# A change to a kernel

A Trainium2 kernel in Tile. Each change is traced through the code before it is run; then its result is given, and at the end why.

## The inputs

From the reference program:

~~~python
kernel_name = 'mk_decoder_preln_d1_seqx_r8_3b52e6'
~~~

The reference program's inputs, by name, type and shape:

~~~text
x: float32 [16, 64, 256]
ctx_512: float32 [16, 64, 64]
L0_attn_wq_codes: float32 [256, 2048]
L0_attn_wq_scales: float32 [8, 2048]
L0_attn_bq: float32 [2048]
L0_attn_wk_codes: float32 [256, 2048]
L0_attn_wk_scales: float32 [8, 2048]
L0_attn_bk: float32 [2048]
L0_attn_wv_codes: float32 [256, 2048]
L0_attn_wv_scales: float32 [8, 2048]
L0_attn_bv: float32 [2048]
L0_attn_wo_codes: float32 [2048, 256]
L0_attn_wo_scales: float32 [64, 256]
L0_attn_bo: float32 [256]
L0_xattn_Wq: float32 [2048, 256]
L0_xattn_w_kc_q: float32 [16, 128, 192]
L0_xattn_w_kc_kv: float32 [16, 128, 64]
L0_xattn_W_qr: float32 [16, 192, 64]
L0_xattn_W_kr: float32 [16, 64, 64]
L0_xattn_Wo: float32 [256, 2048]
L0_ffn_Wg: float32 [16, 256]
L0_ffn_W1: float32 [16, 176, 256]
L0_ffn_W3: float32 [16, 176, 256]
L0_ffn_W2: float32 [16, 256, 176]
L0_ffn_Ws1: float32 [352, 256]
L0_ffn_Ws3: float32 [352, 256]
L0_ffn_Ws2: float32 [256, 352]
~~~

## The kernel

This version passes the check below. Parts that the changes do not touch are left out, as marked.

~~~python
from contextlib import ExitStack, contextmanager
import concourse.bass as bass
import concourse.tile as tile
from concourse import mybir
from concourse.masks import make_identity
from concourse._compat import with_exitstack
F32 = mybir.dt.float32
F32R = mybir.dt.float32r
U32 = mybir.dt.uint32
I32 = mybir.dt.int32
AF = mybir.ActivationFunctionType
ALU = mybir.AluOpType
AX = mybir.AxisListType
B, S, D = 16, 64, 256
NT = B * S
NI = NT // 128
NH, HD = 16, 128
GH = 2
NG = NH // GH
DC, DCQ, R = 64, 192, 64
HQ = DCQ // 2
NQ = NH // 4
E, INTER, NGRP, TOPK, TOPKG = 16, 176, 4, 4, 2
SLOTS = 384
SHI = 2 * INTER
# ... lines 26 to 32 stand in the diff
    (0, 0, 96, 0, 0, 0),
    (0, 96, 32, 1, 1, 0),
    (1, 0, 64, 0, 1, 32),
    (1, 64, 64, 1, 2, 0),
    (2, 0, 32, 0, 2, 64),
    (2, 32, 32, 1, 3, 0),
# ... lines 39 to 44 left out
def decoder_layer(ctx: ExitStack, tc: tile.TileContext, a: dict, out: bass.AP):
    nc = tc.nc
    PSUM = bass.MemoryType.PSUM
    const = ctx.enter_context(tc.tile_pool(name="const", bufs=1))
    acts = ctx.enter_context(tc.tile_pool(name="acts", bufs=1))
    small = ctx.enter_context(tc.tile_pool(name="small", bufs=3))
    dram = ctx.enter_context(tc.tile_pool(name="dram", bufs=1, space=bass.MemoryType.DRAM))
    ps_mm = ctx.enter_context(tc.tile_pool(name="ps_mm", bufs=4, space=PSUM))
    ps_at = ctx.enter_context(tc.tile_pool(name="ps_at", bufs=2, space=PSUM))
    ps_av = ctx.enter_context(tc.tile_pool(name="ps_av", bufs=2, space=PSUM))
    xw = ctx.enter_context(tc.tile_pool(name="xw", bufs=2))
    def mm_tile(rows=128, cols=512):
        return ps_mm.tile([128, 512], F32, tag="mm", name="mm")[:rows, :cols]
    def at_tile(shape):
        return ps_at.tile(shape, F32, tag="at", name="at")
# ... lines 60 to 62 left out
    def after(*instructions):
        with ExitStack() as order:
            for ins in instructions:
                order.enter_context(tc.issue_after(ins))
            yield
    def matmuls(ps, pairs):
        for n, (l, r) in enumerate(pairs):
            m = nc.tensor.matmul(ps, lhsT=l, rhs=r, start=(n == 0), stop=(n == len(pairs) - 1))
        return m.ins
    def three(left, right):
        return [(left[0], right[0]), (left[0], right[1]), (left[1], right[0])]
    def parts_of(src, hi, lo, eng=None):
        nc.scalar.copy(hi, src)
        return (eng or nc.vector).tensor_tensor(lo, src, hi, ALU.subtract).ins
    x_pairs = [acts.tile([128, 2, D], F32, tag=f"x{n}", name=f"x{n}") for n in range(NI // 2)]
    x = [t[:, i, :] for t in x_pairs for i in range(2)]
# ... lines 79 to 82 left out
    for n, eng in ((2, nc.sync), (3, nc.scalar)):
        eng.dma_start(
            out=x_pairs[n],
            in_=a["x"][n * 256 : n * 256 + 256, :].rearrange("(i p) d -> p i d", p=128),
        )
    ident = const.tile([128, 128], F32, tag="ident", name="ident")
    make_identity(nc, ident)
    idle = av_tile()
    for n in range(22):
        nc.tensor.transpose(idle[:, n % 4 * 128 : n % 4 * 128 + 128], ident, ident)
    half_power = const.tile([128, 4], F32, tag="half_power", name="half_power")
    nc.gpsimd.memset(half_power, -0.5)
    bqkv = const.tile([128, 3, NH], F32, tag="bqkv", name="bqkv")
    bo = const.tile([128, D], F32, tag="bo", name="bo")
# ... lines 97 to 110 stand in the diff
        xn_t = []
        order = ExitStack()
        for half in halves:
            mv = small.tile([128, 4, 2], F32, tag="ln_mv", name="ln_mv")
            for k in range(4):
                st = small.tile([128, 6], F32, tag="ln_st", name="ln_st")
                if which == 1 and half == 1 and k == 0:
                    order.enter_context(tc.issue_after(scaled[-1]))
# ... lines 119 to 121 left out
            variances.append(
                nc.vector.tensor_scalar(var, mv[:, :, 1], EPS, None, ALU.add).ins
            )
            rstd = small.tile([128, 4], F32, tag="ln_rstd", name="ln_rstd")
            rstds.append(nc.gpsimd.tensor_tensor(rstd, var, half_power, ALU.pow).ins)
            shift = small.tile([128, 4], F32, tag="ln_shift", name="ln_shift")
            with after(*lows[:1] if which == 1 else ()):
                shifts.append(
                    nc.vector.scalar_tensor_tensor(
                        shift, mv[:, :, 0], -1.0, rstd, ALU.mult, ALU.mult
                    ).ins
                )
            xn = []
            if which == 1 and half == 1:
                order.enter_context(tc.issue_after(lows[-1]))
            for k in range(4):
                t = rows[k] if rows else small.tile([128, D], F32, tag="ln_x", name="ln_x", bufs=4)
                if k % 2:
                    scaled.append(
                        nc.vector.tensor_scalar(
                            t, x[half * 4 + k], rstd[:, k : k + 1], shift[:, k : k + 1],
                            ALU.mult, ALU.add,
                        ).ins
                    )
                else:
                    norms.append(
                        nc.scalar.activation(
                            t, x[half * 4 + k], AF.Identity,
                            bias=shift[:, k : k + 1], scale=rstd[:, k : k + 1],
                        ).ins
                    )
                xn.append(t)
            parts = [
# ... lines 155 to 157 left out
            for c in range(2):
                ps = mm_tile() if which == 1 else av_tile()
                for k in range(4):
                    turned.append(
# ... lines 162 to 165 left out
                        ).ins
                    )
                highs.append(nc.scalar.copy(parts[0][:, c, :], ps).ins)
                lows.append(
                    nc.vector.tensor_tensor(
                        parts[1][:, c, :], ps, parts[0][:, c, :], ALU.subtract
                    ).ins
                )
            xn_t.append(parts)
            for last in (variances[-1], highs[-1]):
                order.enter_context(tc.issue_after(last))
# ... lines 177 to 183 stand in the diff
        others.append(sent)
    def behind(read, writes):
        for w in writes:
            tc.add_manual_dep(
                read,
                w.name,
                mybir.DependencyInfo(mybir.DependencyClass.Sync, mybir.DependencyReason.DATA),
# ... lines 191 to 208 stand in the diff
        nc.scalar.copy(w[0], t)
        for eng, cols in (
            (nc.vector, slice(0, W_UP)),
            (down_lo, slice(W_UP, W_COLS)),
        ):
            eng.tensor_tensor(w[1][:, cols], t[:, cols], w[0][:, cols], ALU.subtract)
        return w
    def expert_up(w, xs, n):
        ps = [mm_tile(cols=n) for _ in range(3)]
        return ps, [expert_up_part(k, w, xs, t) for k, t in enumerate(ps)][-1]
    def expert_up_part(k, w, xs, ps):
        pairs = []
        for c in range(2):
            cols = slice((c * 3 + k) * 128, (c * 3 + k + 1) * 128)
            pairs += three([p[:, cols] for p in w], [p[:, c, :] for p in xs])
        return matmuls(ps, pairs)
    def expert_output(ps, w, h_p, cols):
        w2 = [[p[:, W_UP + k * D : W_UP + (k + 1) * D] for p in w] for k in range(2)]
        h = [p[:, cols] for p in h_p]
        return matmuls(
            ps,
            [
                (h[0], w2[0][0]),
                (h[0], w2[0][1]),
                (h[1], w2[0][0]),
                (h[2], w2[1][0]),
                (h[2][:64], w2[1][1][:64]),
            ],
        )
    with ExitStack() as attn:
        soft = attn.enter_context(tc.tile_pool(name="soft", bufs=3))
        raw = attn.enter_context(tc.tile_pool(name="raw", bufs=1))
        xc = attn.enter_context(tc.tile_pool(name="xc", bufs=1))
        def softmax(sc, scale, eng=None):
            shape = [128, 8, S]
            m = small.tile([128, 8], F32, tag="sm_m", name="sm_m")
            nc.vector.tensor_reduce(m, sc, AX.X, ALU.max)
            p = soft.tile(shape, F32, tag="p", name="p")
            nc.vector.tensor_tensor(p, sc, m.unsqueeze(2).broadcast_to(shape), ALU.subtract)
            exps.append(nc.scalar.activation(p, p, AF.Exp, scale=scale).ins)
            s = small.tile([128, 8], F32, tag="sm_s", name="sm_s")
            nc.vector.tensor_reduce(s, p, AX.X, ALU.add)
            nc.vector.reciprocal(s, s)
            pn = soft.tile(shape, F32, tag="pn", name="pn")
# ... lines 253 to 258 left out
        def transposed(pn):
            ps = at_tile([128, 8, S])
            for n in range(4):
                last = nc.tensor.transpose(
# ... lines 263 to 278 left out
        def context_steps():
# ... lines 280 to 298 left out
            for half in range(2):
# ... lines 300 to 304 left out
                for n in range(2):
                    rows = slice(n * 64, n * 64 + 64)
# ... lines 307 to 311 left out
        def quad_steps(qd, weights, pool):
            hs = slice(4 * qd, 4 * qd + 4)
# ... lines 314 to 360 left out
            for tiles in ((0, 1), (2,)):
                ps = mm_tile().rearrange("p (t b n d) -> p t b n d", t=2, b=2, n=2)
                for t, row, n, blk, h, j in PIECES:
                    if t not in tiles:
                        continue
                    rows = slice(row, row + n)
# ... lines 367 to 374 left out
                for t, row, n, blk, h, j in PIECES:
                    if t in tiles:
                        rows = slice(row, row + n)
# ... lines 378 to 400 left out
        with tc.tile_pool(name="sw", bufs=2, side="right") as sw, tc.tile_pool(name="sa", bufs=2, side="right") as sa:
            loads, loaded, mults, adds = [], {}, {}, []
            def load_weights(gr, names):
                for n in names:
                    k = "qkvo".index(n)
                    code = sw.tile([128, 2, 256], F32, tag="code", name="code", bufs=3)
                    scale = sw.tile([128, 2, 256], F32, tag="scale", name="scale", bufs=3)
                    nc.sync.dma_start(out=code, in_=a["codes"][gr, :, k])
                    load = nc.sync.dma_start(
# ... lines 410 to 421 left out
            ws = {}
# ... lines 423 to 512 left out
            for h in range(NH + 3):
# ... lines 514 to 523 left out
                pt = transposed(pns.pop(h - 2)) if 0 <= h - 2 < NH else None
                if 0 <= h - 1 < NH:
                    pns[h - 1] = head_scores(qks.pop(h - 1))
                if h == 1:
                    multiply(gr + 1, "qkv", softened[-1])
                    for i in range(NI):
                        with after(mults["v"]):
                            adds.append(nc.gpsimd.tensor_tensor(x[i], x[i], bo, ALU.add).ins)
                if h < NH:
                    qks[h] = head_qk(ws[gr], h)
                if pt is not None:
                    os[h - 2] = head_values(vs[(h - 2) // GH], pt, h - 2)
                if h < NH and h % GH == 0:
                    vs[gr] = values_of(ws[gr])
                for _ in range(EARLY.get(h, 0)):
                    with tc.issue_after(adds[-1]):
                        next(early, None)
                if h >= 3 and (h - 3) % GH == GH - 1:
                    g = (h - 3) // GH
                    parts = ws.pop(g), [os.pop(g * GH + k) for k in range(GH)]
                    if g < NG - 1:
                        project(*parts)
                    else:
                        project(*parts, range(4))
                        xn_t2 = layernorm_t(2, (0,))
                        with tc.issue_after(variances[-1]):
                            project(*parts, range(4, NI))
                        for _ in early:
                            pass
        fs = ctx.enter_context(
            tc.tile_pool(name="fs", bufs=1, side="right", reuse_waits="tile")
        )
        normed = [None, None]
        upto = fs.tile([128, 128], F32, tag="upto", name="upto")
        ones = fs.tile([128, 128], F32, tag="ones", name="ones")
        first_slot = fs.tile([128, 4, E], F32, tag="first_slot", name="first_slot")
        carry = fs.tile([128, 4 * E], F32, tag="carry", name="carry")
        spill = fs.tile([128, TOPK, NI], F32, tag="spill", name="spill")
        wg_p = fs.tile([128, 2, 2, E], F32R, tag="wg_p", name="wg_p")
        ws2_p = [fs.tile([128, 3, D], F32R, tag=f"ws2{n}", name=f"ws2{n}") for n in range(2)]
        ws13_p = []
        logits = [fs.tile([128, 4, E], F32, tag=f"lg{h}", name=f"lg{h}") for h in range(2)]
# ... lines 566 to 571 stand in the diff
        before = fs.tile([128, NI + 1, E], F32, tag="before", name="before")
        def load_shared(raw_of):
            nc.sync.dma_start(out=upto, in_=a["upto"])
            nc.sync.dma_start(
                out=first_slot.rearrange("p i e -> p (i e)"),
# ... lines 577 to 580 left out
            nc.sync.dma_start(out=row_of, in_=a["row_of"])
# ... lines 582 to 591 left out
                nc.sync.dma_start(out=t, in_=a["Ws13"][:, n])
                parts_of(t, ws13_p[0][:, n], ws13_p[1][:, n])
            for k in range(3):
                n = min(128, SHI - k * 128)
                t = raw_of(2 + k // 2)[:n, k % 2, :D]
# ... lines 597 to 602 stand in the diff
        def best(vals, n, sel):
            m = sel.shape[2]
            top = fs.tile([128, 4, 8], F32, tag="top", name="top")
            left = fs.tile(list(vals.shape), F32, tag=f"left{m}", name=f"left{m}")
            for k in range(4):
# ... lines 608 to 611 left out
            nc.vector.tensor_tensor(sel, left[:, :, :m], vals[:, :, :m], ALU.not_equal)
        def choices(nth, sel):
            ch = fs.tile([128, TOPK, 4, E], F32, tag="ch", name="ch")
            for k in range(TOPK):
                nc.vector.scalar_tensor_tensor(
                    ch[:, k], nth, k + 1.0, sel, ALU.is_equal, ALU.mult
                )
            return ch
        def choose(half):
            ps = av_tile()[:, : 8 * E].rearrange("p (i n e) -> p i n e", i=4, n=2)
            for k in range(4):
                cols = slice(k * 128, (k + 1) * 128)
# ... lines 624 to 626 left out
                        (normed[half][n][:, c, cols], wg_p[:, c].rearrange("p n e -> p (n e)"))
                        for c in range(2)
                        for n in range(2)
                    ],
                )
# ... lines 632 to 637 stand in the diff
            nc.vector.memset(groups, -3 * BIG)
            nc.vector.tensor_reduce(groups[:, :, :NGRP], by_group, AX.X, ALU.max)
            limit = fs.tile([128, 4, NGRP], F32, tag="limit", name="limit")
            best(groups, TOPKG, limit)
            nc.vector.tensor_scalar(limit, limit, 2 * BIG, -BIG, ALU.mult, ALU.add)
            cand = fs.tile([128, 4, E + 4], F32, tag="cand", name="cand", bufs=2)
            nc.vector.memset(cand, -3 * BIG)
            nc.vector.tensor_tensor(
                cand[:, :, :E].rearrange("p i (g e) -> p i g e", e=per),
                by_group,
                limit.unsqueeze(3).broadcast_to([128, 4, NGRP, per]),
                ALU.min,
            )
            sel, nth = selected[half], places[half]
            best(cand, TOPK, sel)
            i0 = 4 * half
            for k in range(4):
                nc.vector.tensor_tensor(
                    before[:, i0 + k + 1, :], before[:, i0 + k, :], sel[:, k, :], ALU.add
                )
            ps = av_tile()[:, : 4 * E].rearrange("p (i e) -> p i e", e=E)
            nc.tensor.matmul(ps, lhsT=upto, rhs=sel, start=True, stop=False)
# ... lines 660 to 669 stand in the diff
                sel.rearrange("p i e -> p (i e)"),
                0.0,
# ... lines 672 to 687 stand in the diff
            nc.vector.scalar_tensor_tensor(slot, over[half], -FAR, slot, ALU.mult, ALU.add)
            ch = choices(nth, sel)
            of = fs.tile([128, TOPK, 4, E], F32, tag="of", name="of")
            nc.vector.tensor_tensor(
                of, ch, slot.unsqueeze(1).broadcast_to([128, TOPK, 4, E]), ALU.mult
            )
            nc.vector.tensor_reduce(slots[half], of, AX.X, ALU.add)
            to = targets[half]
            aimed = nc.vector.tensor_tensor(to, slots[half], spill[:, :, i0 : i0 + 4], ALU.max)
            return scored, placed.ins, aimed.ins
        def send(half, choices=range(TOPK)):
            to = targets[half]
            for k in choices:
                for i in range(4):
                    sent = nc.gpsimd.indirect_dma_start(
                        out=xd[: TOPK * NT + (E - 1 - k) * SLOTS],
                        out_offset=bass.IndirectOffsetOnAxis(ap=to[:, k, i : i + 1], axis=0),
                        in_=rows[half][i // 2][:, i % 2, :],
                        in_offset=None,
                    ).ins
                    side_by_side(sent, sent_rows)
                    sent_for[k].append(sent)
        def slots_are_short():
            ps = av_tile()[:, :E]
            nc.tensor.matmul(ps, lhsT=ones, rhs=before[:, NI, :], start=True, stop=True)
            most = fs.tile([128, 1], F32, tag="most", name="most")
            nc.vector.tensor_reduce(most, ps[:, : E - 1], AX.X, ALU.max)
            short = fs.tile([128, 1], I32, tag="short", name="short")
            nc.vector.tensor_scalar(short, most, SLOTS + 0.5, None, ALU.is_gt)
            return nc.values_load(short[:1], min_val=0, max_val=1)
        def weights_without_slot(half, p):
            w = over[half]
# ... lines 720 to 753 stand in the diff
            ps = []
            for w in range(2):
                t = mm_tile(rows=n)
                pairs = []
                for c in range(2):
# ... lines 759 to 764 left out
            silus.append(nc.scalar.activation(g, ps[0], AF.Silu).ins)
# ... lines 766 to 768 left out
            nc.scalar.copy(h, ps[1])
            return g, h
        def shared_hidden(k, g, up, pool, h_p=None):
            n = min(128, SHI - k * 128)
            h = pool.tile([128, 512], F32, tag=f"rt{k % 2}0", name="sgh")[:n]
            nc.vector.tensor_tensor(h, up, g, ALU.mult)
            h_p = [
                t[:n]
                for t in h_p
                or [
                    pool.tile([128, 512], F32R, tag=f"c_t{m}", name=f"sh{m}", bufs=4)
# ... lines 780 to 782 left out
            lows.append(parts_of(h, h_p[0], h_p[1]))
            return h_p
        def shared_output(half, hs):
            for k in range(4):
                ps = mm_tile(cols=D)
                cols = slice(k * 128, (k + 1) * 128)
                pairs = []
                for t, h_p in enumerate(hs):
                    n = min(128, SHI - t * 128)
                    pairs += three([p[:, cols] for p in h_p], [w[:n, t, :] for w in ws2_p])
                matmuls(ps, pairs)
                i = half * 4 + k
                nc.vector.tensor_tensor(x[i], ps, x[i], ALU.add)
# ... lines 796 to 804 stand in the diff
        ):
            def rope_table(t, k):
                return rope_q[:, t, k : k + 1, :].broadcast_to([128, 8, S])
            def rotated_queries(w_q, half, roped):
                for t in range(3):
                    m = []
                    for ab in range(2):
                        ps = mm_tile()
                        cols = slice(t * 128, (t + 1) * 128)
# ... lines 814 to 820 left out
                        ps3 = ps.rearrange("p (b s) -> p b s", s=S)
                        for k in range(2):
                            mt = xa.tile(
                                [128, 8, S], F32, tag=f"rt{ab}{k}", name=f"rt{ab}{k}"
                            )
                            nc.vector.tensor_tensor(mt, ps3, rope_table(t, 2 * ab + k), ALU.mult)
                            m.append(mt)
                    for ab, (one, two, op) in enumerate(
                        ((m[0], m[3], ALU.subtract), (m[2], m[1], ALU.add))
                    ):
                        r = xa.tile([128, 512], F32, tag=f"roped{t}{ab}", name=f"roped{t}{ab}", bufs=1)
                        nc.gpsimd.tensor_tensor(
                            r.rearrange("p (b s) -> p b s", s=S), one, two, op
# ... lines 834 to 836 left out
            def pair_queries(w_s, roped):
                ps = [mm_tile() for _ in range(2)]
                left = [4 if h in (1, 2) else 2 for h in range(4)]
                first = [True] * 4
                for t in range(3):
                    for ab in range(2):
                        for blk in range(2):
                            h = BLOCK_HEADS[t][blk]
                            left[h] -= 1
                            nc.tensor.matmul(
# ... lines 847 to 849 left out
                                start=first[h],
# ... lines 851 to 904 left out
            def dense_weights():
                parts = [
# ... lines 907 to 919 left out
            def dense_up(half, *order):
                ps = []
                for k in range(3):
                    ps.append(mm_tile())
                    with after(order[k]):
                        expert_up_part(k, w_last, normed[half], ps[k])
                g, up, g2, up2 = (
                    xa.tile([128, 512], F32, tag=f"roped{t}", name=f"dense{t}", bufs=1)
                    for t in ("00", "01", "20", "21")
                )
                silus.append(nc.scalar.activation(g, ps[0], AF.Silu).ins)
                nc.scalar.copy(up, ps[1])
                silus.append(nc.scalar.activation(g2[64:], ps[2][:64], AF.Silu).ins)
                nc.scalar.copy(up2[64:], ps[2][64:])
                return g, up, g2, up2
            def dense_gated(g, up, g2, up2):
                h_p = [
                    xa.tile([128, 512], F32R, tag=f"roped1{n}", name=f"dense1{n}", bufs=1)
                    for n in range(2)
                ]
                h_p.append(xa.tile([128, 512], F32R, tag="q_r", name="dense2"))
                nc.vector.tensor_tensor(g, up, g, ALU.mult)
                parts_of(g, h_p[0], h_p[1])
                nc.vector.tensor_tensor(g2[:64], up2[64:], g2[64:], ALU.mult)
                parts_of(g2[:64], h_p[2][:64], h_p[2][64:])
                return h_p
            def dense_out(h_p, half, tiles, add):
                for k in tiles:
                    ps = av_tile()[:, :D]
                    expert_output(ps, w_last, h_p, slice(k * 128, k * 128 + 128))
                    add(half, k, ps)
# ... lines 951 to 955 left out
            for n in range(len(units) + 2):
# ... lines 957 to 963 left out
                pts_n = [transposed(pn) for pn in pns.pop(n - 2, ())]
                if n - 1 in here:
                    q_rs = pair_queries(weights[units[n - 1][0]][1], roped.pop(n - 1))
# ... lines 967 to 974 left out
                if n == 0:
                    with tc.issue_after(highs[-1]), tc.issue_after(lows[-1]):
# ... lines 977 to 986 left out
                    pass
                if n == 3:
                    next(prep)
                else:
                    for _ in prep:
# ... lines 992 to 999 stand in the diff
                            ("wq", [128, 2, SHI]),
                            ("wkq", [128, 2, SHI]),
                            ("wqr", [128, 2, D]),
                            ("wot", [128, 2, D]),
                            ("wkr", [128, 2, E]),
                        )[k])
                    )
                if n == 6:
                    rows[0] = [raw_tile(tag, [128, 2, ROW]) for tag in ("wq", "wkq")]
                    normed[0] = layernorm_t(3, (0,), token_rows(0))[0]
                if n == 7:
                    choose(0)
# ... lines 1012 to 1019 stand in the diff
                        .rearrange("p a b c d -> p (a b c d)")[:, : 2 * ROW]
                        .rearrange("p (a b) -> p a b", a=2)
                        for _ in range(2)
                    ]
                    normed[1] = layernorm_t(3, (1,), token_rows(1))[0]
                    high = highs[-1]
                    scored, placed, aimed = choose(1)
# ... lines 1027 to 1032 left out
                    hs = []
                    for k in range(3):
                        with after(*pn_turned[(0 if k else 1) :]):
                            up = shared_up(0, k, xa)
                            part = [t[:, k * 512 : (k + 1) * 512] for t in sh]
                            hs.append(shared_hidden(k, *up, xa, part))
                    with after(projected, scaled[-1]):
                        shared_output(0, hs)
                    with after(high):
                        dense_ups = dense_up(0, turned[-1], scored, scored)
                    with after(aimed, scored):
                        ups = [shared_up(1, 0, xa)]
                    with after(aimed, placed):
                        ups.append(shared_up(1, 1, xa))
                        hs = [shared_hidden(k, *ups[k], xa) for k in range(2)]
                        ups.append(shared_up(1, 2, xa))
                        hs.append(shared_hidden(2, *ups[2], xa))
# ... lines 1050 to 1055 stand in the diff
    fy = ctx.enter_context(tc.tile_pool(name="fy", bufs=2, reuse_waits="tile"))
    gated, up_done = [None], [None]
    def expert_weights(src, down_lo=nc.gpsimd):
        return weight_parts(
            src,
            fw.tile([128, W_COLS], F32, tag="w123", name="w123"),
            [
                fw.tile([128, W_COLS], F32R, tag=f"w123{n}", name=f"w123{n}", bufs=3)
# ... lines 1064 to 1067 left out
    def expert_inputs(e):
        t = fx.tile([128, SLOTS // 128, ROW], F32, tag="xr", name="xr", bufs=3)
        first = TOPK * NT + (E - 2 - e) * SLOTS
        load = nc.sync.dma_start(
            out=t, in_=xd[first : first + SLOTS].rearrange("(b p) d -> p b d", p=128)
        ).ins
        for k in range(min(TOPK, e + 1)):
            behind(load, sent_for[k])
        to = fx.tile([128, SLOTS // 128], U32, tag="to", name="to", bufs=4)
        parts = [fx.tile([128, 2, SLOTS], F32R, tag=f"xs{n}", name=f"xs{n}") for n in range(2)]
        for c in range(2):
            ps = at_tile([128, 512])[:, :SLOTS]
            for b in range(SLOTS // 128):
                nc.tensor.transpose(
# ... lines 1082 to 1090 stand in the diff
            fh.tile([128, SLOTS], F32, tag=tag, name=tag)[:, :n] for tag in ("g", "h", "g2", "h2")
        )
        h_p = [
            fh.tile([128, SLOTS], F32R, tag=tag, name=tag)[:, :n] for tag in ("hp0", "hp1", "hp2")
        ]
        nc.scalar.activation(g, ps[0], AF.Silu)
        nc.vector.tensor_tensor(h, ps[1], g, ALU.mult)
        parts_of(h, h_p[0], h_p[1])
        silus.append(nc.scalar.activation(g2[64:], ps[2][:64], AF.Silu).ins)
# ... lines 1100 to 1146 stand in the diff
        for b in range(2):
            ps = av_tile()[:, :D]
            expert_output(ps, w, h_p, slice(b * 128, b * 128 + 128))
            add(half, 2 * n + b, ps)
    def dense_expert(w, half, add):
# ... lines 1152 to 1158 stand in the diff
        if e == 2:
            low = lows[-1]
            hs[e - 1] = expert_hidden(ws[e - 1], xs[e - 1][0], SLOTS)
        if e < E - 1:
            low = lows[-1]
            with tc.issue_after(up_done[0] if e == 2 else low):
                xs[e] = expert_inputs(e)
            if e >= 1:
                with tc.issue_after(low), tc.issue_after(silus[-1]):
                    ws[e] = expert_weights(a["W123"][e], nc.vector if e < 3 else nc.gpsimd)
# ... lines 1169 to 1207 stand in the diff
                dense_expert(w, half, add_over)
                t = fs.tile([128, 4, E], F32, tag="slot", name="w_next")
                nc.vector.tensor_copy(t[:, :, 1:], w_over[half][:, :, 1:])
                nc.vector.tensor_copy(w_over[half][:, :, : E - 1], t[:, :, 1:])
        for i in range(NI):
            nc.sync.dma_start(out=out[i * 128 : (i + 1) * 128, :], in_=x[i])
def _rope(length, dim):
    import numpy as np
    inv = np.float32(1.0) / np.float32(10000.0) ** (
        np.arange(0, dim, 2, dtype=np.float32) / np.float32(dim)
    )
    f = np.arange(length, dtype=np.float32)[:, None] * inv[None, :].astype(np.float32)
    return (np.repeat(g(f).astype(np.float32), 2, axis=-1) for g in (np.sin, np.cos))
def _expert_weights(w1, w3, w2):
    import numpy as np
    rest = INTER - 128
    out = np.zeros((E, 128, W_COLS), np.float32)
    up = out[:, :, : W_UP].reshape(E, 128, 2, 3, 128)
    for w, k, c0 in ((w1, 0, 0), (w3, 1, 64)):
        t = w.reshape(E, INTER, 2, 128).transpose(0, 3, 2, 1)
        up[:, :, :, k, :] = t[..., :128]
        up[:, :, :, 2, c0 : c0 + rest] = t[..., 128:]
    down = out[:, :, W_UP:].reshape(E, 128, 2, D)
# ... lines 1231 to 1235 left out
def kernel(**inputs):
    import numpy as np
    import concourse.bacc as bacc
    from concourse.bass_utils import run_bass_kernel_spmd
    v = {k: np.asarray(a) for k, a in inputs.items()}
    sa, xa, ff = "L0_attn_", "L0_xattn_", "L0_ffn_"
    arrays = {"x": v["x"].reshape(NT, D), "ctx": v["ctx_512"].reshape(NT, DC)}
    for part, rows in (("codes", 128), ("scales", 4)):
        w = []
        for n in "qkvo":
            t = v[f"{sa}w{n}_{part}"]
            if n == "o":
                w.append(t.reshape(NG, GH, rows, D).transpose(0, 2, 1, 3))
            else:
                w.append(t.reshape(2, rows, NG, GH * HD).transpose(2, 1, 0, 3))
        arrays[part] = np.stack(w, axis=2)
    arrays["scales"] = np.repeat(arrays["scales"], 4, axis=1)
    arrays["bqkv"] = np.stack([v[f"{sa}b{n}"].reshape(NH, HD).T for n in "qkv"], axis=1)
    arrays["bo"] = v[sa + "bo"]
    arrays["Wq"] = v[xa + "Wq"]
    arrays["w_kc_q"] = v[xa + "w_kc_q"]
    arrays["w_kc_kv"] = v[xa + "w_kc_kv"]
    arrays["W_qrT"] = v[xa + "W_qr"].transpose(2, 0, 1)
    arrays["W_krT"] = v[xa + "W_kr"].transpose(2, 0, 1)
    arrays["Wo"] = v[xa + "Wo"].T
    arrays["W123"] = _expert_weights(*(v[ff + n] for n in ("W1", "W3", "W2")))
    arrays["Ws13"] = np.stack(
        [v[ff + n].reshape(SHI, 2, 128).transpose(2, 1, 0) for n in ("Ws1", "Ws3")], axis=1
    )
    arrays["Ws2"] = v[ff + "Ws2"].T
    arrays["Wg"] = v[ff + "Wg"].reshape(E, 2, 128).transpose(2, 1, 0)
    sin, cos = (t.T for t in _rope(S, DCQ))
    j = np.arange(4 * HQ) % HQ
    tables = np.stack([cos[j], sin[j + HQ], cos[j + HQ], sin[j]], axis=1)
    arrays["rope_q"] = tables.reshape(3, 128, 4, S).transpose(1, 0, 2, 3)
    sin, cos = _rope(S, DC)
    arrays["rope_k"] = np.tile(np.stack([cos, sin], axis=1), (2, 1, 1))
    t = np.arange(128)
    arrays["upto"] = (t[:, None] <= t[None, :]).astype(np.float32)
# ... lines 1275 to 1286 stand in the diff
    nc = bacc.Bacc("TRN2", target_bir_lowering=False, num_devices=1)
    aps, feed = {}, {}
    for name, arr in arrays.items():
        arr = np.ascontiguousarray(arr)
        feed[f"in_{name}"] = arr
# ... lines 1292 to 1299 stand in the diff
~~~

## The check

Each version is built for the chip and then run in the instruction-level simulator with its race detector on. The run must end, and the outputs must be finite and agree with the reference within bounds. A version can fail by a data race, a semaphore race, a deadlock, NaN or inf, wrong values, a read of memory that it has not written, or a refusal by the build. The simulator fills memory that was never written with NaN and refuses most reads of bytes that still belong to an earlier tile. Tile gives a tile its slot at its first write; tiles of one tag take their slots in the order in which the code first writes them, while other ready work may be reordered; a deadlock over slots is found when the kernel is built.

## Change 1, to the kernel above

~~~diff
--- before.py
+++ after.py
@@ -26,7 +26,7 @@
 EPS = 1e-5
 W_UP = 2 * 3 * 128
 W_COLS = W_UP + 2 * D
-ROW = D + E
+ROW = D + 1 + E
 BIG = 1e38
 FAR = 65536.0
 PIECES = (
@@ -97,14 +97,15 @@
     rope_q = const.tile([128, 3, 4, S], F32, tag="rope_q", name="rope_q")
     rope_k = const.tile([128, 2, DC], F32, tag="rope_k", name="rope_k")
     pts = [const.tile([128, 8, 2, S], F32, tag=f"pt{n}", name=f"pt{n}") for n in range(3)]
-    zeros = const.tile([128, D], F32, tag="zeros", name="zeros")
-    for t in (*pts, zeros):
+    empty = const.tile([128, ROW], F32, tag="empty", name="empty")
+    for t in pts:
         nc.gpsimd.memset(t, 0.0)
     n_pt, pn_turned = [0], []
     def load_constants():
         nc.sync.dma_start(out=bo, in_=a["bo"].partition_broadcast(128))
         nc.sync.dma_start(out=rope_q, in_=a["rope_q"])
         nc.sync.dma_start(out=rope_k, in_=a["rope_k"])
+        nc.sync.dma_start(out=empty, in_=a["empty"])
     variances, rstds, shifts, highs, lows = [], [], [], [], []
     norms, scaled, turned, silus, exps, softened = [], [], [], [], [], []
     def layernorm_t(which, halves=(0, 1), rows=None):
@@ -177,7 +178,6 @@
         order.close()
         return xn_t
     xd = dram.tile([TOPK * NT + (E - 1) * SLOTS, ROW], F32, tag="xd", name="xd")
-    yd = dram.tile([(E - 1) * SLOTS + TOPK * NT, D], F32, tag="yd", name="yd")
     def side_by_side(sent, others):
         for other in others:
             tc.declare_no_dep(sent, other, reason="each writes rows of its own")
@@ -191,18 +191,11 @@
                 reason="it reads rows of each",
             )
     def clear_slots(part, parts):
-        n_in, n_out = (E - 1) * SLOTS, TOPK * NT
-        for rows, first, n, p in ((xd, n_out, n_in, 80), (yd, n_in, n_out, 128)):
-            n //= parts
-            first += part * n
-            rows = rows[first : first + n].rearrange("(p r) d -> p r d", p=p)
-            nc.sync.dma_start(
-                out=rows[:, :, :D], in_=zeros[:p].unsqueeze(1).broadcast_to([p, n // p, D])
-            )
-        n = n_in // parts
-        first = n_out + part * n
+        n = (E - 1) * SLOTS // parts
+        first = TOPK * NT + part * n
         nc.sync.dma_start(
-            out=xd[first : first + n, D:], in_=a["empty"][part * n : (part + 1) * n]
+            out=xd[first : first + n].rearrange("(r p) d -> p r d", p=128),
+            in_=empty.unsqueeze(1).broadcast_to([128, n // 128, ROW]),
         )
     def weight_parts(src, t, w, down_lo):
         nc.sync.dma_start(out=t, in_=src)
@@ -566,6 +559,7 @@
         over = [fs.tile([128, 4, E], F32, tag=f"over{h}", name=f"over{h}") for h in range(2)]
         selected = [fs.tile([128, 4, E], F32, tag=f"sel{h}", name=f"sel{h}") for h in range(2)]
         places = [fs.tile([128, 4, E], F32, tag=f"nth{h}", name=f"nth{h}") for h in range(2)]
+        weights_of = [fs.tile([128, 4, E], F32, tag=f"r_p{h}", name=f"r_p{h}") for h in range(2)]
         slots = [fs.tile([128, TOPK, 4], F32, tag=f"slot{h}", name=f"slot{h}") for h in range(2)]
         row_of = fs.tile([128, NI], F32, tag="row_of", name="row_of")
         targets = [fs.tile([128, TOPK, 4], U32, tag=f"to{h}", name=f"to{h}") for h in range(2)]
@@ -597,6 +591,9 @@
                 nc.sync.dma_start(out=t, in_=a["Ws2"][k * 128 : k * 128 + n, :])
                 parts_of(t, ws2_p[0][:n, k, :], ws2_p[1][:n, k, :])
         def token_rows(half):
+            for n, t in enumerate(rows[half]):
+                i = 4 * half + 2 * n
+                nc.gpsimd.tensor_copy(t[:, :, D], row_of[:, i : i + 2])
             return [rows[half][k // 2][:, k % 2, :D] for k in range(4)]
         rows = [None, None]
         sent_rows, sent_for = [], [[] for _ in range(TOPK)]
@@ -632,6 +629,10 @@
             lg = logits[half]
             nc.vector.tensor_copy(lg, ps[:, :, 1, :])
             nc.vector.tensor_tensor(lg, ps[:, :, 0, :], lg, ALU.add)
+            soft = weights_of_experts(half)
+            for n, t in enumerate(rows[half]):
+                two = slice(2 * n, 2 * n + 2)
+                nc.scalar.copy(t[:, :, D + 1 :], soft[:, two])
             per = E // NGRP
             by_group = lg.rearrange("p i (g e) -> p i g e", e=per)
             groups = fs.tile([128, 4, NGRP + 6], F32, tag="groups", name="groups", bufs=2)
@@ -660,10 +661,6 @@
             placed = nc.tensor.matmul(
                 ps, lhsT=ones, rhs=before[:, i0 : i0 + 4, :], start=False, stop=True
             )
-            back = fs.tile([128, 4], F32, tag="back", name="back")
-            nc.vector.scalar_tensor_tensor(
-                back, sel[:, :, E - 1], -float(NT), row_of[:, i0 : i0 + 4], ALU.mult, ALU.add
-            )
             nc.vector.tensor_tensor_scan(
                 nth.rearrange("p i e -> p (i e)"),
                 carry,
@@ -672,16 +669,6 @@
                 ALU.mult,
                 ALU.add,
             )
-            for n, t in enumerate(rows[half]):
-                two = slice(2 * n, 2 * n + 2)
-                nc.vector.scalar_tensor_tensor(
-                    t[:, :, D:],
-                    nth[:, two],
-                    -float(NT),
-                    back[:, two].unsqueeze(2).broadcast_to([128, 2, E]),
-                    ALU.mult,
-                    ALU.add,
-                )
             slot = fs.tile([128, 4, E], F32, tag="slot", name="slot")
             nc.vector.tensor_tensor(slot, ps, first_slot, ALU.add)
             nc.vector.tensor_scalar(over[half], ps, SLOTS + 0.5, None, ALU.is_gt)
@@ -720,34 +707,25 @@
             nc.vector.tensor_tensor(w, w, selected[half], ALU.mult)
             nc.vector.tensor_tensor(w, w, p, ALU.mult)
             return w
-        def weights_of_choices(half):
+        def weights_of_experts(half):
             shape = [128, 4, E]
             lg = logits[half]
             m = fs.tile([128, 4], F32, tag="r_m", name="r_m")
             nc.vector.tensor_reduce(m, lg, AX.X, ALU.max)
-            p = fs.tile(shape, F32, tag=f"r_p{half}", name=f"r_p{half}")
+            p = weights_of[half]
             nc.vector.tensor_tensor(p, lg, m.unsqueeze(2).broadcast_to(shape), ALU.subtract)
             exps.append(nc.scalar.activation(p, p, AF.Exp).ins)
             s = fs.tile([128, 4], F32, tag="r_s", name="r_s")
             nc.vector.tensor_reduce(s, p, AX.X, ALU.add)
             nc.vector.reciprocal(s, s)
             nc.vector.tensor_tensor(p, p, s.unsqueeze(2).broadcast_to(shape), ALU.mult)
-            sel = selected[half]
+            return p
+        def weights_of_last(half):
             last = fs.tile([128, 4], F32, tag=f"cl{half}", name=f"cl{half}")
-            nc.vector.tensor_tensor(last, sel[:, :, E - 1], p[:, :, E - 1], ALU.mult)
-            nth = fs.tile(shape, F32, tag="slot", name="nth_back")
             nc.vector.tensor_tensor(
-                nth, places[half], sel[:, :, E - 1 :].broadcast_to(shape), ALU.add
+                last, selected[half][:, :, E - 1], weights_of[half][:, :, E - 1], ALU.mult
             )
-            ch = choices(nth, sel)
-            kept = fs.tile(shape, F32, tag="slot", name="kept")
-            nc.vector.scalar_tensor_tensor(kept, over[half], 0.5, p, ALU.is_lt, ALU.mult)
-            nc.vector.tensor_tensor(
-                ch, ch, kept.unsqueeze(1).broadcast_to([128, TOPK, 4, E]), ALU.mult
-            )
-            w = fs.tile([128, TOPK, 4], F32, tag=f"cw{half}", name=f"cw{half}")
-            nc.vector.tensor_reduce(w, ch, AX.X, ALU.add)
-            return w, last, p
+            return last
         def shared_up(half, k, pool):
             n = min(128, SHI - k * 128)
             cols = slice(k * 128, k * 128 + n)
@@ -796,9 +774,9 @@
         def add_last(half, k, ps):
             i = half * 4 + k
             nc.vector.scalar_tensor_tensor(
-                x[i], ps, routed[half][1][:, k : k + 1], x[i], ALU.mult, ALU.add
+                x[i], ps, last_of[half][:, k : k + 1], x[i], ALU.mult, ALU.add
             )
-        routed = []
+        last_of = [None, None]
         with (
             tc.tile_pool(name="xb", bufs=1, reuse_waits="tile") as xb,
             tc.tile_pool(name="xa", bufs=2, reuse_waits="tile") as xa,
@@ -992,8 +970,8 @@
                         pass
                 if n < 4:
                     with after(quad_loads[(1, 2, 2, 3)[n]]):
-                        for part in range(2):
-                            clear_slots(2 * n + part, 8)
+                        for part in ((0, 1), (2, 3), (4, 5, 6), (7, 8))[n]:
+                            clear_slots(part, 9)
                 if n == 5:
                     load_shared(
                         lambda k: raw_tile(*(
@@ -1012,8 +990,7 @@
                     send(0)
                 if n == 8:
                     w_last = dense_weights()
-                    with after(exps[-1]):
-                        routed.append(weights_of_choices(0))
+                    last_of[0] = weights_of_last(0)
                 if n == 9:
                     rows[1] = [
                         xw.tile([128, 3, 2, 2, DC], F32, tag="w_s", name="rows1")
@@ -1050,6 +1027,15 @@
                         h_p = dense_gated(*dense_ups)
                         shared_output(1, hs)
                         dense_out(h_p, 0, range(4), add_last)
+                        last_of[1] = weights_of_last(1)
+                        h_p = dense_gated(*dense_up(1, placed, placed, placed))
+                        dense_out(h_p, 1, range(4), add_last)
+                    nc.sync.dma_start(out=out[NT:], in_=empty[:, :D])
+                    for n in range(NI // 2):
+                        nc.sync.dma_start(
+                            out=out[n * 256 : n * 256 + 256].rearrange("(i p) d -> p i d", p=128),
+                            in_=x_pairs[n],
+                        )
     fw = ctx.enter_context(tc.tile_pool(name="fw", bufs=2, reuse_waits="tile"))
     fx = ctx.enter_context(tc.tile_pool(name="fx", bufs=2, reuse_waits="tile"))
     fh = ctx.enter_context(tc.tile_pool(name="fh", bufs=2, reuse_waits="tile"))
@@ -1082,9 +1068,11 @@
                     ps[:, b * 128 : (b + 1) * 128], t[:, b, c * 128 : (c + 1) * 128], ident
                 )
             lows.append(parts_of(ps, parts[0][:, c, :], parts[1][:, c, :]))
+        weight = fx.tile([128, SLOTS // 128], F32, tag="weight", name="weight", bufs=4)
         with tc.issue_after(lows[-1]):
-            nc.vector.tensor_copy(to, t[:, :, D + e])
-        return parts, to
+            nc.vector.tensor_copy(to, t[:, :, D])
+            nc.vector.tensor_copy(weight, t[:, :, D + 1 + e])
+        return parts, to, weight
     def expert_hidden(w, xs, n):
         ps, up_done[0] = expert_up(w, xs, n)
         g, h, g2, h2 = (
@@ -1100,47 +1088,33 @@
         nc.vector.tensor_tensor(h2[:64], ps[2][64:], g2[64:], ALU.mult)
         gated[0] = parts_of(h2[:64], h_p[2][:64], h_p[2][64:])
         return h_p
-    def send_outputs(e, w, h_p, to):
-        last = []
+    def send_outputs(e, w, h_p, to, weight):
         y = fy.tile([128, SLOTS // 128, D], F32, tag="y", name="y")
         ps = [av_tile() for _ in range(2)]
         for b in range(SLOTS // 128):
             cols = slice(b * 128, (b + 1) * 128)
-            last.append(expert_output(ps[b // 2][:, b % 2 * D : (b % 2 + 1) * D], w, h_p, cols))
-            last.append(
-                (nc.vector.tensor_copy if b == 1 and e < E - 3 else nc.scalar.copy)(
-                    y[:, b, :], ps[b // 2][:, b % 2 * D : (b % 2 + 1) * D]
-                ).ins
-            )
+            product = ps[b // 2][:, b % 2 * D : (b % 2 + 1) * D]
+            expert_output(product, w, h_p, cols)
+            if b == 1:
+                nc.vector.tensor_scalar(
+                    y[:, b, :], product, weight[:, b : b + 1], None, ALU.mult
+                )
+            else:
+                nc.scalar.activation(
+                    y[:, b, :], product, AF.Copy, scale=weight[:, b : b + 1]
+                )
+        sends = []
         for b in range(SLOTS // 128):
             sent = nc.gpsimd.indirect_dma_start(
-                out=yd[: (E - 1) * SLOTS + min(TOPK, E - 1 - e) * NT],
+                out=out,
                 out_offset=bass.IndirectOffsetOnAxis(ap=to[:, b : b + 1], axis=0),
                 in_=y[:, b, :],
                 in_offset=None,
+                compute_op=ALU.add,
             ).ins
-            side_by_side(sent, returned)
-            last.append(sent)
-        return last
-    def load_outputs(k):
-        tiles = []
-        for n in range(NI // 2):
-            t = fy.tile([128, 2, D], F32, tag="got", name="got", bufs=9)
-            first = (E - 1) * SLOTS + (TOPK - 1 - k) * NT + n * 256
-            got = nc.sync.dma_start(
-                out=t, in_=yd[first : first + 256].rearrange("(i p) d -> p i d", p=128)
-            ).ins
-            behind(got, returned)
-            tiles.append(t)
-        return tiles
-    def add_outputs(k, got, cw):
-        for i in range(NI):
-            y, w = got[i // 2][:, i % 2], cw[i // 4][:, k, i % 4 : i % 4 + 1]
-            if i % 3 == 2:
-                nc.scalar.activation(y, y, AF.Copy, scale=w)
-                nc.gpsimd.tensor_tensor(x[i], x[i], y, ALU.add)
-            else:
-                nc.vector.scalar_tensor_tensor(x[i], y, w, x[i], ALU.mult, ALU.add)
+            side_by_side(sent, sends)
+            behind(sent, returned[-1:])
+        returned.extend(sends)
     def dense_hidden(w, half, n):
         return expert_hidden(w, [p[:, :, n * 256 : n * 256 + 256] for p in normed[half]], 256)
     def dense_output(w, h_p, half, n, add):
@@ -1152,7 +1126,7 @@
         for n in range(2):
             dense_output(w, dense_hidden(w, half, n), half, n, add)
     returned = []
-    ws, xs, hs, got = {}, {}, {}, {}
+    ws, xs, hs = {}, {}, {}
     with tc.issue_after(lows[-1]), tc.issue_after(silus[-1]):
         ws[0] = expert_weights(a["W123"][0], nc.vector)
     for e in range(E + 1):
@@ -1169,39 +1143,21 @@
         if 0 <= e - 1 < E - 1 and e != 2:
             hs[e - 1] = expert_hidden(ws[e - 1], xs[e - 1][0], SLOTS)
         if e - 2 >= 0:
-            if e == E:
-                with tc.issue_after(gated[0]):
-                    h_p = dense_hidden(w_last, 1, 0)
-            last = send_outputs(e - 2, ws.pop(e - 2), hs.pop(e - 2), xs.pop(e - 2)[1])
+            send_outputs(e - 2, ws.pop(e - 2), hs.pop(e - 2), *xs.pop(e - 2)[1:])
             if e - 2 == E - TOPK - 2:
                 short = slots_are_short()
-            if e == 6:
-                with tc.issue_after(gated[0]), tc.issue_after(silus[-1]):
-                    routed.append(weights_of_choices(1))
-            k = e - 2 - (E - 1 - TOPK)
-            if k >= 0:
-                got[k] = load_outputs(k)
-    with ExitStack() as behind_last:
-        for ins in (*last, gated[0]):
-            behind_last.enter_context(tc.issue_after(ins))
-        cw = [r[0] for r in routed]
-        add_outputs(0, got[0], cw)
-        dense_output(w_last, h_p, 1, 0, add_last)
-        add_outputs(1, got[1], cw)
-        dense_output(w_last, dense_hidden(w_last, 1, 1), 1, 1, add_last)
-        for k in range(2, TOPK):
-            add_outputs(k, got[k], cw)
-    for i in range(NI):
-        (nc.sync if i % 2 == 0 else nc.scalar).dma_start(
-            out=out[i * 128 : (i + 1) * 128, :], in_=x[i]
-        )
     def add_over(half, k, ps):
         i = half * 4 + k
         nc.vector.scalar_tensor_tensor(
             x[i], ps, w_over[half][:, k, :1], x[i], ALU.mult, ALU.add
         )
     with tc.If(short > 0):
-        w_over = [weights_without_slot(half, routed[half][2]) for half in range(2)]
+        for n in range(NI // 2):
+            load = nc.sync.dma_start(
+                out=x_pairs[n],
+                in_=out[n * 256 : n * 256 + 256].rearrange("(i p) d -> p i d", p=128),
+            ).ins
+        w_over = [weights_without_slot(half, weights_of[half]) for half in range(2)]
         with tc.For_i(0, E - 1, 1) as e:
             w = expert_weights(a["W123"][bass.ds(e, 1)].rearrange("o p c -> p (o c)"))
             for half in range(2):
@@ -1275,12 +1231,9 @@
     first = TOPK * NT + np.arange(E - 1)[::-1] * SLOTS - 1
     arrays["first_slot"] = np.tile(np.append(first, -FAR), 4).astype(np.float32)
     arrays["carry"] = np.tile(np.arange(E) > 0, 4).astype(np.float32)
-    arrays["row_of"] = (
-        (E - 1) * SLOTS + TOPK * NT + np.arange(NT).reshape(NI, 128).T
-    ).astype(np.float32)
-    arrays["empty"] = np.tile(
-        np.arange((E - 1) * SLOTS)[:, None].astype(np.float32), (1, E)
-    )
+    arrays["row_of"] = np.arange(NT).reshape(NI, 128).T.astype(np.float32)
+    arrays["empty"] = np.zeros((128, ROW), np.float32)
+    arrays["empty"][:, D] = NT + t
     arrays["spill"] = (
         np.arange(TOPK * NT).reshape(TOPK, NI, 128).transpose(2, 0, 1)
     ).astype(np.float32)
@@ -1292,8 +1245,8 @@
         aps[name] = nc.dram_tensor(
             f"in_{name}", arr.shape, mybir.dt.from_np(arr.dtype), kind="ExternalInput"
         ).ap()
-    out = nc.dram_tensor("out_0", (NT, D), F32, kind="ExternalOutput").ap()
+    out = nc.dram_tensor("out_0", (NT + 128, D), F32, kind="ExternalOutput").ap()
     with tile.TileContext(nc, schedule_with_timeline_sim=True) as tc:
         decoder_layer(tc, aps, out)
     r = run_bass_kernel_spmd(nc, [feed], core_ids=[0])
-    return r.results[0]["out_0"].reshape(B, S, D)
+    return r.results[0]["out_0"][:NT].reshape(B, S, D)
~~~

### Trace

1. Hunks in order.
- `ROW` becomes 256+1+16 = 273.
- `zeros` becomes `empty` [128, 273], loaded by DMA.
- `yd` is removed.
- `clear_slots` writes only `xd`, in 9 parts.
- `weights_of` (tags `r_p0`, `r_p1`) is allocated early.
- `token_rows` writes column D from `row_of`.
- `choose` runs the softmax and writes columns D+1 onward. `back` and the old tail are removed.
- `weights_of_choices` is split into `weights_of_experts` and `weights_of_last`; `routed` becomes `last_of`.
- Both dense halves now run inside the attention scope, and `x` is then stored to `out`.
- `expert_inputs` adds a `weight` tile.
- `send_outputs` scales the product and scatters with `compute_op=ALU.add` into `out`.
- `load_outputs` and `add_outputs` go. The `If` reloads `x` from `out`.
- `row_of`, `empty` and the size of `out` (1024+128 rows) change.

2. Are all slots of `xd` cleared? n = 15·384/9 = 640, so r = 5. The tuples (0,1), (2,3), (4,5,6), (7,8) cover parts 0 to 8. The first part starts at row 4096, the middle part 4 at 6656, and part 8 at 9216, ending at 9856 = 4096+5760. Every start is a multiple of 128, so slot p of a block receives `empty[p]`. The source is [128,1,273] broadcast to [128,5,273], which matches the destination. Closed by `for part in ((0, 1), (2, 3), (4, 5, 6), (7, 8))[n]`.

3. Is `empty` written before it is read? `load_constants` also loads `bo`, which is added to `x` at `h == 1`. The clears stand under `n < 4` in the later unit loop. The call itself is left out, but `bo` needs it before the adds. Closed.

4. Are the row tiles complete before `send`? Columns 0..255 come from the layernorm. Column 256 comes from `nc.gpsimd.tensor_copy(t[:, :, D], row_of[:, i : i + 2])`, [128,2] on both sides and SBUF only, so legal for GpSimd. Columns 257..272 come from `nc.scalar.copy(t[:, :, D + 1 :], soft[:, two])`, [128,2,16] on both sides. `row_of` is loaded at n = 5, `token_rows(0)` runs at n = 6, and `rows[0]` is assigned on the line before. Size: 2·273 = 546 fits both the 1024-element `wq` tile and the 768-element `w_s` tile. Closed.

5. Are the weights written under the name that is read? `weights_of_experts` writes `p = weights_of[half]` in `choose`. `weights_of_last(0)` runs at n = 8 after `choose(0)`, and `weights_of_last(1)` follows `choose(1)`. `selected` is written by `best` inside `choose`. `add_last` reads `last_of[half][:, k : k + 1]`, a [128,1] scalar. Closed.

6. Does the second `dense_up` close a slot cycle? It reuses `roped00`, `roped01`, `roped20`, `roped21` with bufs=1. `dense_gated(*dense_ups)` and `dense_out(h_p, 0, ...)` are written first, so the old readers precede the new writers. `placed` is a matmul of the earlier `choose(1)`. No cycle appears in the printed lines.

7. `send_outputs` operands: a VectorE multiply has one PSUM tensor and a [128,1] SBUF scalar. A ScalarE Copy takes a pointer scale, as the removed `add_outputs` did. `xs.pop(e - 2)[1:]` yields `to, weight`. y is fp32 and `out` is fp32, so no cast. The accumulate is issued on GpSimd; the Trainium skill's DMA page gives per-element accumulate to SWDGE only. Legal.

8. Values: an empty slot carries zero rows, zero weights and target 1024+p, and `out[NT:]` is stored as zeros. A real slot adds weight·y to its token row. An overflowed token lands in the spill rows and is not added. The sums agree with the old ones if every add is kept.

9. Are the adds kept apart? Every expert's sends are read-modify-writes of `out`. Trip for expert 0: `returned` is empty, so `behind(sent, returned[-1:])` adds nothing. b=0, 1, 2 are mutually released by `side_by_side(sent, sends)`, which also appends (`others.append(sent)`). Then `returned.extend(sends)` leaves three entries. Expert 1: all three of its sends get a manual edge from `returned[-1]`, expert 0's b=2, and from nothing else. The same holds for expert 7, and for expert 14 against expert 13's b=2.

10. Does the edge on b=2 cover b=0 and b=1? Those were declared independent of b=2, so b=2 does not wait for them. The Trainium skill's DMA page says that two DMAs through the same engine are not ordered in completion, and that an accumulate loses another write landing between its read and its write unless the earlier semaphore is awaited. A token chosen by experts 0 and 1 in slot 5 of each has its row added by expert 0's b=0 and expert 1's b=0. No printed manual edge joins those two directly.

11. Could automatic tracking supply the missing edges? `out` is an `nc.dram_tensor`, not a pool tile like `xd`. Even for the tile `xd`, the code lists every writer explicitly: `for k in range(min(TOPK, e + 1)): behind(load, sent_for[k])`. The removed `behind(got, returned)` also listed all of them. Whether the builder adds WAW edges for `out` against each earlier send is not settled by a printed line. If it does, the cross-expert pairs close.

12. Do the three sends of one expert touch separate rows? `declare_no_dep` gives the reason "each writes rows of its own". Previously `empty` gave each slot its own index through `np.arange((E - 1) * SLOTS)`. Now `arrays["empty"][:, D] = NT + t` repeats for every block. Take a count of 200 for an expert: slots 200..255 are empty in b=1, partitions 72..127, targets 1096..1151. All of b=2 is empty, with targets 1024..1151. Rows 1096..1151 are therefore accumulated by both b=1 and b=2. The mean load is 1024·4/16 = 256, so some expert below 256 is to be expected. The declaration removes any automatic order here, so step 11's escape does not apply.

13. Does that overlap change values? Both add zero to zero, so the returned `[:NT]` is unaffected. It is nevertheless two accesses to the same DRAM bytes with no wait between them.

14. Initial stores: `nc.sync.dma_start(out=out[...], in_=x_pairs[n])` precede expert 0's sends with no manual edge; only tracking of `out` could order them. The `If` reload assigns `load` and never passes it to `behind`. That path runs only when some count exceeds 384.

15. Weighing: shapes, writers and operands close. The strongest finding is step 12, the shared trash rows between sends explicitly made independent. Next is step 10, token rows of consecutive experts held back by only one of three sends, then step 14. Step 12's and step 14's are unordered accesses to DRAM, and step 10's may be unless step 11's edges exist; a race detector meets such an access before any lost add shows in values. The remaining doubt is whether the detector resolves indirect rows, honours the declaration or takes one queue as ordered. The forecast is a data race.

Verdict before the run: it fails with a data race (chance of passing: 30 in 100).

### Result

The version failed with a data race.

~~~text
RaceCondition: Single-core race (core 0)
READ(out_0) without proper synchronization with prior op WRITE(out_0) that updates DMASW1_49 to 80, but this READ only waited on DMASW1_49 >= 64. Both are SDMA packets (numbered per (queue, engine) ring, over the whole run, in the order their producers registered them): prior is packet #33 on SWDGE queue 0 (qPoolDynamic) engine 8; current is packet #34 on SWDGE queue 0 (qPoolDynamic) engine 8: same ring (engine 8), but no packet from #33 up to (not including) #34 carries DMB, and a bit on the later packet itself orders nothing before it. Remedy: DMB on the earlier packet (or one between them)  [cut]
Prior Instruction I-5457 :  PL DMACopy wait:S[Activation_49]>=396 out=[dt.float32@out_0_set:[[256, 1152], [1, 256]]] in=[dt.float32@y_5428_set+512:[[768, 128], [1, 256]], dt.uint32@to_5284_set+2:[[3, 128], [1, 1]], R[Pool_last_index_5455]] queue=qPoolDynamic mode=Copy oob_is_err=True cce_op=AluOpType.add single_packet=False ant_dge_precooked=False  update:S[DMASW1_49]+=16
Current Instruction I-5454 :  PL DMACopy wait:S[DVE_49]>=702 out=[dt.float32@out_0_set:[[256, 1152], [1, 256]]] in=[dt.float32@y_5428_set+256:[[768, 128], [1, 256]], dt.uint32@to_5284_set+1:[[3, 128], [1, 1]], R[Pool_last_index_5452]] queue=qPoolDynamic mode=Copy oob_is_err=True cce_op=AluOpType.add single_packet=False ant_dge_precooked=False  update:S[DMASW2_49]+=16
~~~

## Trying a fix

Step 12 found it: I-5454 (`y` offset 256, block 1) accumulates into padding rows that I-5457 (offset 512, block 2) wrote, waiting for `DMASW1_49` 64 instead of 80. `side_by_side` freed them; the message is cut. Chaining every send also closes step 10's partial wait.

~~~diff
--- before.py
+++ after.py
@@ -1104,5 +1104,4 @@
                     y[:, b, :], product, AF.Copy, scale=weight[:, b : b + 1]
                 )
-        sends = []
         for b in range(SLOTS // 128):
             sent = nc.gpsimd.indirect_dma_start(
@@ -1113,7 +1112,6 @@
                 compute_op=ALU.add,
             ).ins
-            side_by_side(sent, sends)
             behind(sent, returned[-1:])
-        returned.extend(sends)
+            returned.append(sent)
     def dense_hidden(w, half, n):
         return expert_hidden(w, [p[:, :, n * 256 : n * 256 + 256] for p in normed[half]], 256)
~~~

Each accumulate now waits for the full completion of the one before, within an expert and across experts, so shared padding rows and repeated token rows are both ordered. Rows inside one send are distinct. The new edges follow code order, so they should close no slot cycle. What remains is a fault the first one hid: the initial stores of `out` against the sends, which step 14 left open, or the values. A pass is likelier than not. Chance of passing: 76 in 100.

The patched version passed the check.

The run confirms that a wait between the sends removes the reported race; the patched version was not run on a chip. The chain cures the fault but adds more order than needed: scatters aimed at separate rows wait too, so the overlap the change declared within an expert is given up. That step 10's pairs needed it is not proven. The `If` reload still leaves `load` unused.

## Why change 1 failed

An accumulate reads its destination. Within one ring a later packet's write comes after an earlier packet's read, but its read after an earlier write is not ordered. The Trainium skill's DMA page asks for a wait on the earlier semaphore.

Before the change the scatters only wrote, and `np.arange((E - 1) * SLOTS)` gave each slot an index of its own, so the declaration was true.

For the reported pair only the checker objects: both add zero to zero in rows that `[:NT]` discards.

The trace in hindsight. Step 12 decided it, with the exact pair, and step 13 rightly found the values harmless. Step 11 overstates one point: the edges it quotes list scatters only, while the `clear_slots` stores, which also write `xd`, stand in no printed list.

The runs settle step 15's doubts. The first kernel passed with scatters declared independent over overlapping ranges, and the change failed with the same declaration. So the checker tells indirect rows apart, and the declaration does not quiet it. One ring is not taken as order for a read after an earlier write.

Step 15 goes too far in calling step 14's initial stores unordered: the patched version leaves them without a manual edge, and the checker raised nothing there. Step 10 stays open, since the chain closed it together with step 12. The `If` path is not shown to have run. Step 3 leaned on a left-out call, and step 6 on printed lines only.

To carry over. Where scatters are declared independent, whether they write or accumulate, compute the targets of the padding slots too: an index that two of them share makes the declaration false, even if the values there are harmless and the rows are discarded.
